# A change to a kernel

A Trainium2 kernel in raw Bass. Each change is traced through the code before it is run; then its result is given, and at the end why.

## The inputs

The reference program's inputs, by name, type and shape:

~~~text
x: float32 [16, 256, 128]
ctx_1024: float32 [16, 64, 128]
L0_xattn_Wq: float32 [128, 128]
L0_xattn_bq: float32 [128]
L0_xattn_Wk: float32 [128, 128]
L0_xattn_bk: float32 [128]
L0_xattn_Wv: float32 [128, 128]
L0_xattn_bv: float32 [128]
L0_xattn_Wo: float32 [128, 128]
L0_xattn_bo: float32 [128]
L0_ffn_Wr: float32 [128, 8]
L0_ffn_br: float32 [8]
L0_ffn_W1: float32 [8, 128, 512]
L0_ffn_b1: float32 [8, 512]
L0_ffn_W2: float32 [8, 512, 128]
L0_ffn_b2: float32 [8, 128]
~~~

## The kernel

This version passes the check below. Parts that the changes do not touch are left out, as marked.

~~~python
import numpy as np
import concourse.bass as bass
from concourse import mybir
from contextlib import ExitStack
F32 = mybir.dt.float32
F32R = mybir.dt.float32r
U32 = mybir.dt.uint32
ALU = mybir.AluOpType
ACT = mybir.ActivationFunctionType
AX_X = mybir.AxisListType.X
P = 128
# ... lines 12 to 20 stand in the diff
    COL[_name] = (_at, _at + _w)
    _at += _w
CONST_W = _at
FIRST_W = COL["wv_t"][0]
def xattn_moe_kernel(nc, x, ctx_t, consts, experts, out):
    B, TOK, D = x.shape
    KEYS = ctx_t.shape[2] // 2
    QT = TOK // P
    HD = D // HEADS
# ... lines 30 to 32 left out
    HALF = P // 2
    GROUPS = 4
    PAIRS = HEADS // 2
    SCALE = 1.0 / float(np.sqrt(np.float32(HD)))
    assert D == P and QT == 2 and 2 * KEYS == P and HD == 8 and SLOTS == 4 and B == 16
    with ExitStack() as ctx:
        def sb(name, shape, dt=F32):
            return ctx.enter_context(nc.sbuf_tensor(name, shape, dt))
        def psum(name):
            return ctx.enter_context(nc.psum_tensor(name, [P, 2, TOK], F32))
        def sem(name):
            return ctx.enter_context(nc.semaphore(name))
        cst = sb("cst", [P, CONST_W])
# ... lines 46 to 68 stand in the diff
        negmax_t = sb("negmax_t", [HEADS, 2, TOK], F32R)
        probs_t = sb("probs_t", [P, PAIRS, TOK])
# ... lines 71 to 75 left out
        x_bo = sb("x_bo", [P, 2, QT, D])
        x1 = sb("x1", [P, 2, QT, D])
        x1_b2 = sb("x1_b2", [P, QT, D])
        xn2 = sb("xn2", [P, 2, QT, D])
        xn2_t = sb("xn2_t", [P, 2, TOK])
# ... lines 81 to 84 left out
        EW = F + FC + F + D
        ew = sb("ew", [P, 2, EW])
        hid_t = sb("hid_t", [P, FC, TOK])
# ... lines 88 to 95 stand in the diff
        def const_col(name, k):
            a = COL[name][0] + k
            return cst[:, a:a + 1]
        def b1_of(par, c):
            return ew[:, par, F + c:F + c + 1]
        def w2_of(par, c):
            return ew[:, par, F + FC + c * D:F + FC + (c + 1) * D]
        def b2_of(par):
            return ew[:, par, F + FC + F:EW]
# ... lines 105 to 116 stand in the diff
        up_in = [sem(f"up_in{k}") for k in range(2)]
        down_in = [sem(f"down_in{k}") for k in range(2)]
        y_out = [sem(f"y_out{k}") for k in range(2)]
        numer_in = sem("numer_in")
        denom_in = sem("denom_in")
# ... lines 122 to 127 stand in the diff
        max_done = sem("max_done")
        qlo_done = sem("qlo_done")
# ... lines 130 to 132 left out
        st2_done = sem("st2_done")
        route_done = sem("route_done")
        top_done = sem("top_done")
# ... lines 136 to 141 stand in the diff
        hid_done = sem("hid_done")
        exp_done = sem("exp_done")
        heads_out = sem("heads_out")
        xn2t_done = sem("xn2t_done")
        k_proj = sem("k_proj")
        v_proj = sem("v_proj")
        tr1_done = sem("tr1_done")
        q_proj = sem("q_proj")
        smax_done = sem("smax_done")
        tmax_done = sem("tmax_done")
# ... lines 152 to 155 left out
        logit_done = sem("logit_done")
# ... lines 157 to 169 stand in the diff
        attn_done = sem("attn_done")
        xbo_done = sem("xbo_done")
        x1b2_done = sem("x1b2_done")
        STEPS = range(-3, B + 6)
        def live(n):
            return 0 <= n < B
        def group_of(n):
            return 0 if n < 4 else 1 if n < 10 else 2
        block = ctx.enter_context(nc.Block())
        @block.sync
        def _(sp):
            def load_x(k):
# ... lines 182 to 197 stand in the diff
                if n == 0:
                    sp.wait_ge(qzero_done, 1)
                if n >= 2:
                    sp.wait_ge(s_done, GROUPS * (n - 1))
                for row in (0, 2):
                    sp.dma_start(q_stack[row::4, par].bitcast(F32), q_parts[:, par, 0, :].bitcast(F32)
                                 ).then_inc(qstack_in[par], 16)
                sp.wait_ge(qlo_done, n + 1)
                sp.dma_start(q_stack[1::4, par].bitcast(F32), q_parts[:, par, 1, :].bitcast(F32)
                             ).then_inc(qstack_in[par], 16)
            def stack_max(n):
                par = n % 2
                sp.wait_ge(maxt_done, n + 1)
                if n >= 2:
                    sp.wait_ge(s_done, GROUPS * (n - 1))
                sp.dma_start(q_stack[3::32, par].bitcast(F32), negmax_t[:, par, :].bitcast(F32)
                             ).then_inc(max_in[par], 16)
            def split_heads(n):
                sp.wait_ge(heads_out, n + 1)
                if n >= 1:
                    sp.wait_ge(inv_done, n)
                sp.dma_start(denom[:], heads_sb[1::2]).then_inc(denom_in, 16)
                if n >= 1:
                    sp.wait_ge(attn_done, n)
                sp.dma_start(numer[:], heads_sb[0::2]).then_inc(numer_in, 16)
            def load_expert(n):
                par = n % 2
                sp.wait_ge(id_done, n + 1)
                if n >= 2:
                    sp.wait_ge(down_done, n - 1)
                    sp.wait_ge(x1b2_done, n - 1)
# ... lines 229 to 232 left out
            def store_y(n):
                par = n % 2
                sp.wait_ge(y_done, n + 1)
                sp.dma_start(out[n:n + 1].rearrange("b (p q) d -> p (b q d)", q=QT),
                             y_sb[:, par].rearrange("p q d -> p (q d)")).then_inc(y_out[par], 16)
            for t in STEPS:
# ... lines 239 to 252 left out
                if t == 0:
                    stack_k(1, 4, B, len(KPIECES))
                    load_x(3)
            for par in range(2):
                sp.wait_ge(y_out[par], 16 * (B // 2))
        @block.gpsimd
# ... lines 259 to 300 stand in the diff
                nc.gpsimd.tensor_scalar(k_diag[:, :, a:b, h, :],
                                        k_stack[:, :, a * KEYS:b * KEYS].rearrange("p s (b k) -> p s b k", k=KEYS),
                                        const_col("half_mask", h), const_col("max_rows", h), ALU.mult, ALU.add
                                        ).then_inc(kdiag_done, 1)
            def one_columns():
                nc.gpsimd.tensor_copy(v_all[:, :, :, :, 1].rearrange("p b c r -> p (b c) r"),
                                      const("key_ones").unsqueeze(1).to_broadcast([P, B * PAIRS, 2 * HD])
# ... lines 308 to 314 left out
            def normalise_heads(n):
# ... lines 316 to 319 left out
                nc.gpsimd.tensor_tensor(attn_t[:], numer[:], inv_sum[:], ALU.mult).then_inc(attn_done, 1)
            def add_b2(n):
                par = n % 2
                pool.wait_ge(down_in[par], 16 * (n // 2 + 1))
                if n >= 1:
# ... lines 325 to 377 stand in the diff
                if n >= 2:
                    act.wait_ge(qstack_in[par], 48 * (n // 2))
                    act.wait_ge(smax_done, 4 * (n - 1))
                nc.scalar.activation(q_parts[:, par, 0, :], bank_q[:, 1, :], ACT.Identity,
                                     bias=const("bq_col")).then_inc(qhi_done, 1)
            def exp_group(n, g):
                act.wait_ge(s_done, GROUPS * n + g + 1)
                if g == 0 and n >= 1:
                    act.wait_ge(pv_done, n)
                nc.scalar.activation(probs_t[:, 2 * g:2 * g + 2, :], SCORE_BANK[g][:], ACT.Exp,
                                     scale=SCALE).then_inc(exp_done, 1)
            def copy_heads(n):
# ... lines 390 to 393 left out
                nc.scalar.copy(heads_sb[:], bank_g[:]).then_inc(heads_out, 1)
            def xn2_transposed(n):
                par = n % 2
                act.wait_ge(tr2_done, n + 1)
# ... lines 398 to 416 stand in the diff
                    act.wait_ge(up_in[par], 16 * (n // 2 + 1))
                    if n >= 1:
                        act.wait_ge(down_done, n)
                for c in (2 * half, 2 * half + 1):
                    act.wait_ge(up_done, 2 * n + half + 1)
# ... lines 422 to 452 stand in the diff
            pe.wait_ge(cst_in[0], 16)
# ... lines 454 to 463 stand in the diff
                mm.then_inc(v_proj, 1)
# ... lines 465 to 490 stand in the diff
                    tile, a = c % 4, c // 4
                    mm = nc.tensor.matmul(bank_g[32 * tile:32 * (tile + 1), a, :],
                                          v_all[:, n, c].rearrange("p r k -> p (r k)"), probs_t[:, c, :],
                                          start=True, stop=True, tile_position=(0, 32 * tile))
                mm.then_inc(pv_done, 1)
            def logits(n):
                par = n % 2
                pe.wait_ge(xn2t_done, n + 1)
                if live(n + 4):
                    pe.wait_ge(qlo_done, n + 5)
                if n >= 1:
                    pe.wait_ge(route_done, n)
                nc.tensor.matmul(bank_q[0:1, 0, 0:NE], tok_sum[:, par:par + 1], const("wr"),
                                 start=True, stop=True).then_inc(logit_done, 1)
            def scores_t(n):
# ... lines 506 to 522 stand in the diff
                                mm.then_inc(s_done, 1)
            def project_o(n):
                pe.wait_ge(attn_done, n + 1)
                if live(n + 1):
                    pe.wait_ge(heads_out, n + 2)
                elif live(n - 3):
                    pe.wait_ge(y_done, n - 2)
                for q in range(QT):
                    mm = nc.tensor.matmul(bank_g[:, 0, q * P:(q + 1) * P], attn_t[:, q * P:(q + 1) * P],
                                          const("wo_t"), start=True, stop=True)
# ... lines 533 to 570 stand in the diff
                    pe.wait_ge(down_in[par], 16 * (n // 2 + 1))
                    if live(n + 2):
                        pe.wait_ge(x1_done, n + 3)
                    elif n >= 1:
                        pe.wait_ge(y_done, n)
                pe.wait_ge(hid_done, 4 * n + 2 * half + 2)
                for c in (2 * half, 2 * half + 1):
                    for q in range(QT):
                        mm = nc.tensor.matmul(bank_g[:, 0, q * P:(q + 1) * P], hid_t[:, c, q * P:(q + 1) * P],
                                              w2_of(par, c), start=(c == 0 and q == 0), stop=(c == FC - 1),
                                              skip_group_check=True)
                if half == 1:
                    mm.then_inc(down_done, 1)
# ... lines 584 to 595 stand in the diff
                    scores_for_max(t)
# ... lines 597 to 602 left out
                if live(t - 3):
# ... lines 604 to 664 stand in the diff
                dve.wait_ge(x1b2_done, n + 1)
                if n >= 2:
# ... lines 667 to 680 stand in the diff
                if n >= 1:
                    dve.wait_ge(id_done, n)
                nc.vector.scalar_tensor_tensor(out=route[:], in0=bank_q[0:1, 0, 0:NE], scalar=1.0 / TOK,
                                               in1=const("br_row")[0:1], op0=ALU.mult, op1=ALU.add
# ... lines 685 to 692 left out
            def add_x1(n):
# ... lines 694 to 698 left out
                nc.vector.tensor_tensor(x1[:, par], bank_g[:, 0, :].rearrange("p (q d) -> p q d", q=QT),
                                        x_bo[:, par], ALU.add).then_inc(x1_done, 1)
            def stats2_of(n):
                par = n % 2
                dve.wait_ge(x1_done, n + 1)
                for q in range(QT):
                    st = nc.vector.bn_stats(stats2[:, par, q, :], x1[:, par, q, :])
                st.then_inc(st2_raw, 1)
                dve.wait_ge(st2_raw, n + 1)
                if n >= 2:
                    dve.wait_ge(xn2_done, QT * (n - 1))
                for q in range(QT):
                    st = nc.vector.bn_aggr(mv2[:, par, q, :], stats2[:, par, q, :])
                st.then_inc(st2_done, 1)
            def stats1_of(n):
                par = n % 2
                for k, first in enumerate(XLOADS[:-1]):
                    if n == first:
                        dve.wait_ge(x_in[k], 16)
                for q in range(QT):
# ... lines 719 to 728 stand in the diff
                dve.wait_ge(qhi_done, n + 1)
                if n >= 2:
                    dve.wait_ge(qstack_in[par], 48 * (n // 2))
                nc.vector.scalar_tensor_tensor(
                    out=q_parts[:, par, 1, :], in0=bank_q[:, 1, :], scalar=const("bq_col"),
                    in1=q_parts[:, par, 0, :].bitcast(F32), op0=ALU.add, op1=ALU.subtract
                ).then_inc(qlo_done, 1)
            def invert_sums(n):
                dve.wait_ge(denom_in, 16 * (n + 1))
                if n >= 1:
# ... lines 739 to 776 stand in the diff
    from concourse.bass_utils import run_bass_kernel_spmd as _run
    a = {k: np.asarray(v) for k, v in inputs.items()}
    x, ctx = a["x"], a["ctx_1024"]
    B, TOK, D = x.shape
    KEYS = ctx.shape[1]
    W1, W2 = a["L0_ffn_W1"], a["L0_ffn_W2"]
    NE, _, F = W1.shape
    HD = D // HEADS
    f32 = np.float32
# ... lines 786 to 788 left out
    value_order = by_slot.transpose(2, 0, 3, 1, 4).reshape(D)
    out_order = by_slot.transpose(0, 3, 1, 4, 2).reshape(D)
    parts = {name: np.zeros((P, b - a_), f32) for name, (a_, b) in COL.items()}
    parts["ident"][:] = np.eye(P, dtype=f32)
    parts["wq_t"][:] = a["L0_xattn_Wq"].T[:, rows_of]
    parts["wk_t"][:] = a["L0_xattn_Wk"].T[:, rows_of]
    parts["wv_t"][:] = a["L0_xattn_Wv"].T[:, value_order]
    parts["wo_t"][:] = a["L0_xattn_Wo"].T[out_order]
    parts["bo_row"][:] = a["L0_xattn_bo"][None]
    parts["wr"][:] = a["L0_ffn_Wr"]
    parts["br_row"][:] = a["L0_ffn_br"][None]
    parts["bq_col"][:, 0] = a["L0_xattn_bq"][rows_of]
# ... lines 801 to 814 stand in the diff
        a["L0_ffn_b1"].reshape(NE, F // P, P).transpose(0, 2, 1),
        W2.reshape(NE, F // P, P, D).transpose(0, 2, 1, 3).reshape(NE, P, F // P * D),
        np.broadcast_to(a["L0_ffn_b2"][:, None, :], (NE, P, D)),
    ], axis=2)
    arrays = {"x": x, "ctx_t": np.concatenate([ctx, ctx], axis=1).transpose(0, 2, 1), "consts": consts, "experts": experts}
    nc = _bacc.Bacc("TRN2", target_bir_lowering=False, num_devices=1)
    in_map, args = {}, []
    for name in _ARGS:
        v = np.ascontiguousarray(arrays[name])
# ... lines 824 to 829 left out
~~~

## The check

Each version is built for the chip and then run in the instruction-level simulator with its race detector on. The run must end, and the outputs must be finite and agree with the reference within bounds. A version can fail by a data race, a semaphore race, a deadlock, NaN or inf, wrong values, a read of memory that it has not written, or a refusal by the build. The simulator fills memory that was never written with NaN and refuses most reads of bytes that still belong to an earlier tile.

## Change 1, to the kernel above

~~~diff
--- before.py
+++ after.py
@@ -12,9 +12,9 @@
 HEADS = 16
 SLOTS = 4
 EPS = 1e-5
-_WIDTHS = [("ident", P), ("wq_t", P), ("wk_t", P), ("wr", 8), ("bq_col", 1), ("bk_col", 1), ("head_mask", 8),
+_WIDTHS = [("ident", P), ("wq_t", P), ("wk_t", P), ("wr", 8), ("bq_col", 1), ("bk_col", 1), ("head_mask", SLOTS),
            ("half_mask", 2), ("max_rows", 2), ("key_mask", 2), ("key_ones", 16), ("wv_t", P), ("wo_t", P),
-           ("bv_row", 4 * P), ("bo_row", P), ("br_row", 8)]
+           ("bv_row", P), ("bo_row", P), ("br_row", 8)]
 COL = {}
 _at = 0
 for _name, _w in _WIDTHS:
@@ -46,23 +46,26 @@
         ctx_sb = sb("ctx_sb", [P, B, 2 * KEYS])
         x_sb = sb("x_sb", [P, B, QT, D])
         minus_half = sb("minus_half", [P, QT])
+        minus_one = sb("minus_one", [P, QT])
         eps_sb = sb("eps_sb", [P, QT])
         table_in = sb("table_in", [P, QT])
         stats1 = sb("stats1", [P, 2, QT, 6])
-        mv1 = sb("mv1", [P, 2, QT, 2])
-        rstd1 = sb("rstd1", [P, 2, QT, 1])
-        ve1 = sb("ve1", [P, 2, QT, 1])
+        mv1 = sb("mv1", [P, B, QT, 2])
+        rstd1 = sb("rstd1", [P, B, QT, 1])
+        ve1 = sb("ve1", [P, B, QT, 1])
+        nm1 = sb("nm1", [P, B, QT, 1])
+        shift1 = sb("shift1", [P, B, QT, 1])
         stats2 = sb("stats2", [P, 2, QT, 6])
         mv2 = sb("mv2", [P, 2, QT, 2])
         rstd2 = sb("rstd2", [P, 2, QT, 1])
         ve2 = sb("ve2", [P, 2, QT, 1])
-        xn1 = sb("xn1", [P, 2, QT, D])
+        xn1 = sb("xn1", [P, B, QT, D])
         xn1_t = sb("xn1_t", [P, TOK])
         q_parts = sb("q_parts", [P, 2, 2, TOK], F32R)
         q_stack = sb("q_stack", [P, 2, SLOTS, TOK], F32R)
         k_parts = sb("k_parts", [P, 2, B * KEYS], F32R)
         k_stack = sb("k_stack", [P, SLOTS, B * KEYS])
-        k_all = sb("k_all", [P, 2 * SLOTS, B * KEYS], F32R)
+        k_all = sb("k_all", [P, SLOTS, B * KEYS], F32R)
         k_diag = sb("k_diag", [P, SLOTS, B, 2, KEYS], F32R)
         v_all = sb("v_all", [P, B, PAIRS, 2 * HD, 2])
         negmax = sb("negmax", [P, 2, QT, HEADS])
@@ -88,8 +91,8 @@
         y_sb = sb("y_sb", [P, 2, QT, D])
         bank_a, bank_b, bank_c, bank_d, bank_e, bank_f, bank_g, bank_q = [psum(f"bank_{k}") for k in "abcdefgq"]
         MAX_BANK = [bank_a, bank_b, bank_c, bank_d]
-        SCORE_BANK = [bank_a, bank_b, bank_e, bank_f]
-        UP_BANK = [bank_a, bank_b]
+        SCORE_BANK = [bank_e, bank_f, bank_a, bank_b]
+        UP_BANK = [bank_c, bank_d]
         def const(name):
             a, b = COL[name]
             return cst[:, a:b]
@@ -105,12 +108,14 @@
         def flat(bank):
             return bank.rearrange("p a t -> p (a t)")
         XLOADS = [0, 1, 4, 10, B]
-        KPIECES = [(0, 4, flat(bank_e)), (4, 12, flat(bank_f)), (12, B, flat(bank_g))]
-        V_BANKS = [bank_e, bank_g, bank_f, bank_g]
+        KPIECES = [(0, 4, flat(bank_g)), (4, 12, flat(bank_c)), (12, B, flat(bank_d))]
+        V_BANKS = [bank_c, bank_d, bank_c, bank_d]
         KGROUPS = [(0, 4), (4, 10), (10, B)]
+        AHEAD = {-3: (0,), -2: (1,), -1: (2, 3), 1: (4, 5), 2: (6, 7), 3: (8, 9), 4: (10, 11), 5: (12, 13), 6: (14, 15)}
+        ON_DVE = 2
         x_in = [sem(f"x_in{k}") for k in range(len(XLOADS) - 1)]
         cst_in = [sem(f"cst_in{k}") for k in range(2)]
-        ctx_in = [sem(f"ctx_in{k}") for k in range(2)]
+        ctx_in = [sem(f"ctx_in{k}") for k in range(3)]
         kstack_in = [sem(f"kstack_in{k}") for k in range(2)]
         qstack_in = [sem(f"qstack_in{k}") for k in range(2)]
         max_in = [sem(f"max_in{k}") for k in range(2)]
@@ -122,6 +127,8 @@
         qzero_done = sem("qzero_done")
         klo_done = sem("klo_done")
         kall_dve = sem("kall_dve")
+        kzero_dve = sem("kzero_dve")
+        xn1_dve = sem("xn1_dve")
         v_ready = sem("v_ready")
         st1_raw = sem("st1_raw")
         st1_done = sem("st1_done")
@@ -136,6 +143,9 @@
         id_done = sem("id_done")
         y_done = sem("y_done")
         khi_done = sem("khi_done")
+        kall_act = sem("kall_act")
+        kdiag_act = sem("kdiag_act")
+        xn1_act = sem("xn1_act")
         xn1t_done = sem("xn1t_done")
         qhi_done = sem("qhi_done")
         maxt_done = sem("maxt_done")
@@ -157,13 +167,13 @@
         up_done = sem("up_done")
         down_done = sem("down_done")
         half_set = sem("half_set")
-        kzero_done = sem("kzero_done")
-        kall_pool = sem("kall_pool")
+        kzero_pool = sem("kzero_pool")
+        nm1_done = sem("nm1_done")
+        shift1_done = sem("shift1_done")
         kdiag_done = sem("kdiag_done")
         vones_done = sem("vones_done")
         ve1_done = sem("ve1_done")
         rstd1_done = sem("rstd1_done")
-        xn1_done = sem("xn1_done")
         ve2_done = sem("ve2_done")
         rstd2_done = sem("rstd2_done")
         xn2_done = sem("xn2_done")
@@ -182,16 +192,21 @@
                 a, b = XLOADS[k], XLOADS[k + 1]
                 sp.dma_start(x_sb[:, a:b], x[a:b].rearrange("b (p q) d -> p b q d", q=QT)).then_inc(x_in[k], 16)
             load_x(0)
-            sp.dma_start(ctx_sb[:, 0:4], ctx_t[0:4].rearrange("b p k -> p b k")).then_inc(ctx_in[0], 16)
+            sp.dma_start(ctx_sb[:, 0:4, 0:KEYS], ctx_t[0:4, :, 0:KEYS].rearrange("b p k -> p b k")
+                         ).then_inc(ctx_in[0], 16)
             load_x(1)
             def stack_k(part, a, b, pieces):
                 cols = slice(a * KEYS, b * KEYS)
-                sp.wait_ge(kzero_done, part + 1)
+                if part == 0:
+                    sp.wait_ge(kzero_dve, 1)
+                else:
+                    sp.wait_ge(kzero_pool, 1)
                 sp.wait_ge(khi_done, pieces)
+                for row in range(2):
+                    sp.dma_start(k_stack[row::4, :, cols], k_parts[:, 0, cols].bitcast(F32)
+                                 ).then_inc(kstack_in[part], 16)
                 sp.wait_ge(klo_done, pieces)
-                for row, src in enumerate((0, 0, 1)):
-                    sp.dma_start(k_stack[row::4, :, cols], k_parts[:, src, cols].bitcast(F32)
-                                 ).then_inc(kstack_in[part], 16)
+                sp.dma_start(k_stack[2::4, :, cols], k_parts[:, 1, cols].bitcast(F32)).then_inc(kstack_in[part], 16)
             def stack_q(n):
                 par = n % 2
                 sp.wait_ge(qhi_done, n + 1)
@@ -259,42 +274,35 @@
         def _(pool):
             nc.gpsimd.memset(minus_half[:], -0.5).then_inc(half_set, 1)
             nc.gpsimd.memset(eps_sb[:], EPS).then_inc(half_set, 1)
-            nc.gpsimd.memset(k_stack[:, :, 0:4 * KEYS], 0.0).then_inc(kzero_done, 1)
-            nc.gpsimd.memset(k_stack[:, :, 4 * KEYS:], 0.0).then_inc(kzero_done, 1)
-            def rsqrt(n, mv, ve, rstd, st_done, ve_done, rstd_done):
-                par = n % 2
-                pool.wait_ge(st_done, n + 1)
-                nc.gpsimd.tensor_tensor(ve[:, par], mv[:, par, :, 1:2], eps_sb[:].unsqueeze(2), ALU.add
-                                        ).then_inc(ve_done, 1)
-                pool.wait_ge(ve_done, n + 1)
-                nc.gpsimd.tensor_tensor(rstd[:, par], ve[:, par], minus_half[:].unsqueeze(2), ALU.pow
-                                        ).then_inc(rstd_done, 1)
-                pool.wait_ge(rstd_done, n + 1)
-            def norm1(n):
-                par = n % 2
-                rsqrt(n, mv1, ve1, rstd1, st1_done, ve1_done, rstd1_done)
-                if n >= 2:
-                    pool.wait_ge(tr1_done, n - 1)
-                for q in range(QT):
-                    nc.gpsimd.tensor_scalar(xn1[:, par, q, :], x_sb[:, n, q, :], mv1[:, par, q, 0:1],
-                                            rstd1[:, par, q, :], ALU.subtract, ALU.mult).then_inc(xn1_done, 1)
+            nc.gpsimd.memset(minus_one[:], -1.0).then_inc(half_set, 1)
+            nc.gpsimd.memset(k_stack[:, :, 4 * KEYS:], 0.0).then_inc(kzero_pool, 1)
+            def scale1(n):
+                pool.wait_ge(st1_done, n + 1)
+                nc.gpsimd.tensor_tensor(ve1[:, n], mv1[:, n, :, 1:2], eps_sb[:].unsqueeze(2), ALU.add
+                                        ).then_inc(ve1_done, 1)
+                pool.wait_ge(ve1_done, n + 1)
+                nc.gpsimd.tensor_tensor(rstd1[:, n], ve1[:, n], minus_half[:].unsqueeze(2), ALU.pow
+                                        ).then_inc(rstd1_done, 1)
+                if n >= ON_DVE:
+                    nc.gpsimd.tensor_tensor(nm1[:, n], mv1[:, n, :, 0:1], minus_one[:].unsqueeze(2), ALU.mult
+                                            ).then_inc(nm1_done, 1)
+                    pool.wait_ge(nm1_done, n + 1 - ON_DVE)
+                    pool.wait_ge(rstd1_done, n + 1)
+                    nc.gpsimd.tensor_tensor(shift1[:, n], nm1[:, n], rstd1[:, n], ALU.mult).then_inc(shift1_done, 1)
             def norm2(n):
                 par = n % 2
-                rsqrt(n, mv2, ve2, rstd2, st2_done, ve2_done, rstd2_done)
+                pool.wait_ge(st2_done, n + 1)
+                nc.gpsimd.tensor_tensor(ve2[:, par], mv2[:, par, :, 1:2], eps_sb[:].unsqueeze(2), ALU.add
+                                        ).then_inc(ve2_done, 1)
+                pool.wait_ge(ve2_done, n + 1)
+                nc.gpsimd.tensor_tensor(rstd2[:, par], ve2[:, par], minus_half[:].unsqueeze(2), ALU.pow
+                                        ).then_inc(rstd2_done, 1)
+                pool.wait_ge(rstd2_done, n + 1)
                 if n >= 2:
                     pool.wait_ge(tr2_done, n - 1)
                 for q in range(QT):
                     nc.gpsimd.tensor_scalar(xn2[:, par, q, :], x1[:, par, q, :], mv2[:, par, q, 0:1],
                                             rstd2[:, par, q, :], ALU.subtract, ALU.mult).then_inc(xn2_done, 1)
-            def place_k(group, heads):
-                a, b = KGROUPS[group]
-                cols = slice(a * KEYS, b * KEYS)
-                pool.wait_ge(khi_done, 1 if group == 0 else len(KPIECES))
-                for m in heads:
-                    st = nc.gpsimd.tensor_scalar(k_all[:, m, cols], k_parts[:, 0, cols].bitcast(F32),
-                                                 const_col("head_mask", m), None, ALU.mult)
-                if m == 2 * SLOTS - 1:
-                    st.then_inc(kall_pool, 1)
             def diag_k(group, h):
                 a, b = KGROUPS[group]
                 pool.wait_ge(kstack_in[min(group, 1)], 16 * 3)
@@ -325,53 +333,60 @@
                     pool.wait_ge(y_done, n)
                 nc.gpsimd.tensor_tensor(x1_b2[:], x1[:, par], b2_of(par).unsqueeze(1).to_broadcast([P, QT, D]),
                                         ALU.add).then_inc(x1b2_done, 1)
-            pool.wait_ge(half_set, 2)
+            pool.wait_ge(half_set, 3)
             for t in STEPS:
                 if live(t - 3):
                     add_bo(t - 3)
                     normalise_heads(t - 3)
                 if live(t - 5):
                     add_b2(t - 5)
-                if live(t + 2):
-                    norm1(t + 2)
-                if t == -1:
-                    pool.wait_ge(cst_in[0], 16)
+                if t == 0:
                     pool.wait_ge(cst_in[1], 16)
-                    place_k(0, range(4, 8))
-                if t == 0:
                     diag_k(0, 0)
-                    diag_k(0, 1)
                     one_columns()
-                if t == 1:
-                    place_k(1, range(8))
+                if live(t - 3):
+                    norm2(t - 3)
+                for n in AHEAD.get(t, ()):
+                    scale1(n)
                 if t == 2:
                     diag_k(1, 0)
-                if live(t - 3):
-                    norm2(t - 3)
-                if t == 3:
                     diag_k(1, 1)
-                if t == 4:
-                    place_k(2, range(4))
                 if t == 5:
-                    place_k(2, range(4, 8))
+                    diag_k(2, 0)
                 if t == 6:
-                    diag_k(2, 0)
-                if t == 7:
                     diag_k(2, 1)
         @block.scalar
         def _(act):
             act.dma_start(cst[:, 0:FIRST_W], consts[:, 0:FIRST_W]).then_inc(cst_in[0], 16)
             act.dma_start(cst[:, FIRST_W:], consts[:, FIRST_W:]).then_inc(cst_in[1], 16)
             act.dma_start(ctx_sb[:, 4:], ctx_t[4:].rearrange("b p k -> p b k")).then_inc(ctx_in[1], 16)
+            act.dma_start(ctx_sb[:, 0:4, KEYS:], ctx_t[0:4, :, KEYS:].rearrange("b p k -> p b k")
+                          ).then_inc(ctx_in[2], 16)
             act.wait_ge(half_set, 1)
             nc.scalar.activation(table_in[:], minus_half[:], ACT.Exp)
-            def high_k(pieces):
-                for c in pieces:
-                    a, b, bank = KPIECES[c]
-                    act.wait_ge(k_proj, c + 1)
-                    nc.scalar.activation(k_parts[:, 0, a * KEYS:b * KEYS],
-                                         bank[:, 0:(b - a) * KEYS], ACT.Identity,
-                                         bias=const("bk_col")).then_inc(khi_done, 1)
+            def high_k(c):
+                a, b, bank = KPIECES[c]
+                act.wait_ge(k_proj, c + 1)
+                nc.scalar.activation(k_parts[:, 0, a * KEYS:b * KEYS], bank[:, 0:(b - a) * KEYS], ACT.Identity,
+                                     bias=const("bk_col")).then_inc(khi_done, 1)
+            def place_k(group):
+                a, b = KGROUPS[group]
+                cols = slice(a * KEYS, b * KEYS)
+                act.wait_ge(khi_done, (1, 3, 3)[group])
+                nc.scalar.activation(k_all[:, 3, cols], k_parts[:, 0, cols].bitcast(F32), ACT.Copy,
+                                     scale=const_col("head_mask", 3)).then_inc(kall_act, 1)
+            def diag_k():
+                a, b = KGROUPS[0]
+                act.wait_ge(kstack_in[0], 16 * 3)
+                nc.scalar.activation(k_diag[:, :, a:b, 1, :],
+                                     k_stack[:, :, a * KEYS:b * KEYS].rearrange("p s (b k) -> p s b k", k=KEYS),
+                                     ACT.Identity, scale=const_col("half_mask", 1), bias=const_col("max_rows", 1)
+                                     ).then_inc(kdiag_act, 1)
+            def normalise_x(n):
+                act.wait_ge(shift1_done, n + 1 - ON_DVE)
+                for q in range(QT):
+                    nc.scalar.activation(xn1[:, n, q, :], x_sb[:, n, q, :], ACT.Identity, bias=shift1[:, n, q, :],
+                                         scale=rstd1[:, n, q, :]).then_inc(xn1_act, 1)
             def high_q(n):
                 par = n % 2
                 act.wait_ge(q_proj, n + 1)
@@ -398,19 +413,19 @@
                 if n >= 2:
                     act.wait_ge(up_done, 2 * (n - 1))
                     act.wait_ge(logit_done, n - 1)
-                nc.scalar.activation(xn2_t[:, par, :], bank_e[:, 0, :], ACT.Identity,
+                nc.scalar.activation(xn2_t[:, par, :], bank_f[:, 0, :], ACT.Identity,
                                      accum_out=tok_sum[:, par:par + 1]).then_inc(xn2t_done, 1)
             def max_transposed(n):
                 par = n % 2
                 act.wait_ge(tmax_done, n + 1)
                 if n >= 2:
                     act.wait_ge(max_in[par], 16 * (n // 2))
-                nc.scalar.copy(negmax_t[:, par, :], bank_d[0:HEADS, 0, :]).then_inc(maxt_done, 1)
+                nc.scalar.copy(negmax_t[:, par, :], bank_f[0:HEADS, 0, :]).then_inc(maxt_done, 1)
             def xn1_transposed(n):
                 act.wait_ge(tr1_done, n + 1)
                 if n >= 1:
                     act.wait_ge(q_proj, n)
-                nc.scalar.copy(xn1_t[:], bank_c[:, 0, :]).then_inc(xn1t_done, 1)
+                nc.scalar.copy(xn1_t[:], bank_e[:, 0, :]).then_inc(xn1t_done, 1)
             def relu(n, half):
                 par = n % 2
                 if half == 0:
@@ -422,31 +437,37 @@
                     nc.scalar.activation(hid_t[:, c, :], UP_BANK[half][:, c % 2, :], ACT.Relu,
                                          bias=b1_of(par, c)).then_inc(hid_done, 1)
             for t in STEPS:
+                if t == -2:
+                    high_k(0)
                 if live(t - 2):
                     copy_heads(t - 2)
                 if live(t - 1):
-                    exp_group(t - 1, 0)
-                    exp_group(t - 1, 1)
+                    for g in range(GROUPS):
+                        exp_group(t - 1, g)
                 if live(t + 1):
                     high_q(t + 1)
+                if live(t):
+                    max_transposed(t)
                 if t == 0:
-                    high_k([1, 2])
-                if live(t - 1):
-                    exp_group(t - 1, 2)
+                    diag_k()
+                    high_k(1)
+                    high_k(2)
                 if live(t - 5):
                     relu(t - 5, 0)
-                if live(t):
-                    max_transposed(t)
-                if live(t - 5):
                     relu(t - 5, 1)
-                if live(t - 1):
-                    exp_group(t - 1, 3)
                 if live(t + 2):
                     xn1_transposed(t + 2)
+                if t == -2:
+                    place_k(0)
+                if t == 1:
+                    place_k(1)
+                if t == 3:
+                    place_k(2)
+                for n in AHEAD.get(t, ()):
+                    if n >= ON_DVE:
+                        normalise_x(n)
                 if live(t - 3):
                     xn2_transposed(t - 3)
-                if t == -2:
-                    high_k([0])
         @block.tensor
         def _(pe):
             ident = const("ident")
@@ -454,10 +475,16 @@
             def project_k(c):
                 a, b, bank = KPIECES[c]
                 pe.wait_ge(ctx_in[min(c, 1)], 16)
+                if c >= 1:
+                    pe.wait_ge(max_done, 2 + c)
                 nc.tensor.matmul(bank[:, 0:(b - a) * KEYS], const("wk_t"), ctx_sb[:, a:b, 0:KEYS],
                                  start=True, stop=True).then_inc(k_proj, 1)
             def project_v(quarter):
                 bank = flat(V_BANKS[quarter])
+                pe.wait_ge(max_done, 4 * (quarter // 2 + 1) + 3 + quarter % 2)
+                if quarter == 0:
+                    pe.wait_ge(cst_in[1], 16)
+                    pe.wait_ge(ctx_in[2], 16)
                 for k in range(4):
                     mm = nc.tensor.matmul(bank[:, k * D:(k + 1) * D], ctx_sb[:, 4 * quarter + k, :],
                                           const("wv_t"), start=True, stop=True)
@@ -465,26 +492,38 @@
             def scores_for_max(n):
                 par = n % 2
                 pe.wait_ge(qhi_done, n + 1)
-                pe.wait_ge(kall_dve, 1)
-                pe.wait_ge(kall_pool, group_of(n) + 1)
-                if n >= 2:
-                    pe.wait_ge(exp_done, GROUPS * (n - 2) + 2)
-                pe.wait_ge(xn1t_done, min(n + 2, B))
-                if n >= 1:
-                    pe.wait_ge(maxt_done, n)
-                for q in range(QT):
-                    for i in range(2):
-                        rows = slice(HALF * i, HALF * (i + 1))
-                        nc.tensor.matmul(flat(MAX_BANK[2 * q + i]), q_parts[rows, par, 0, q * P:(q + 1) * P],
-                                         k_all[rows, :, n * KEYS:(n + 1) * KEYS], start=True, stop=True
-                                         ).then_inc(smax_done, 1)
+                pe.wait_ge(kall_dve, group_of(n) + 1)
+                pe.wait_ge(kall_act, group_of(n) + 1)
+                if n >= 1:
+                    pe.wait_ge(max_done, 4 * n)
+                if n == 1:
+                    pe.wait_ge(klo_done, 3)
+                if n == 2:
+                    pe.wait_ge(v_ready, 2 * 4)
+                if n == 3:
+                    pe.wait_ge(v_ready, 4 * 4)
+                if n >= 2:
+                    pe.wait_ge(exp_done, GROUPS * (n - 1))
+                if n >= 6:
+                    pe.wait_ge(hid_done, 4 * (n - 5))
+                for q in range(QT):
+                    for tile in range(4):
+                        rows = slice(32 * tile, 32 * (tile + 1))
+                        mm = nc.tensor.matmul(MAX_BANK[tile][:, q, :], q_parts[rows, par, 0, q * P:(q + 1) * P],
+                                              k_all[rows, :, n * KEYS:(n + 1) * KEYS], start=True, stop=True,
+                                              tile_position=(32 * tile, 0))
+                mm.then_inc(smax_done, 1)
             def heads_product(n):
                 if live(n - 4):
                     pe.wait_ge(y_done, n - 3)
                 elif live(n - 2):
                     pe.wait_ge(x1_done, n - 1)
+                if n >= 1:
+                    pe.wait_ge(heads_out, n)
+                if n % 4 == 0:
+                    pe.wait_ge(v_ready, n + 4)
                 if n == 0:
-                    pe.wait_ge(v_ready, 8)
+                    pe.wait_ge(klo_done, 1)
                     pe.wait_ge(vones_done, 1)
                 pe.wait_ge(exp_done, GROUPS * (n + 1))
                 for c in range(PAIRS):
@@ -506,17 +545,19 @@
                 par = n % 2
                 pe.wait_ge(qstack_in[par], 48 * (n // 2 + 1))
                 pe.wait_ge(max_in[par], 16 * (n // 2 + 1))
-                pe.wait_ge(kdiag_done, 2 * (group_of(n) + 1))
-                if n == 0:
-                    pe.wait_ge(v_ready, 6)
-                if live(n + 1):
-                    pe.wait_ge(max_done, 4 * (n + 1) + 2)
-                for part in range(2):
+                pe.wait_ge(kdiag_done, (1, 3, 5)[group_of(n)])
+                pe.wait_ge(kdiag_act, 1)
+                pe.wait_ge(xn1t_done, min(n + 3, B))
+                for shalf in range(2):
+                    if shalf == 0 and n >= 3:
+                        pe.wait_ge(xn2t_done, n - 2)
+                    if shalf == 1 and live(n + 1):
+                        pe.wait_ge(max_done, 4 * (n + 1) + 2)
                     for low in range(2):
                         for i in range(2):
                             rows = slice(HALF * i, HALF * (i + 1))
-                            slot = 2 * part + low
-                            mm = nc.tensor.matmul(SCORE_BANK[2 * part + i][:, low, :],
+                            slot = 2 * shalf + low
+                            mm = nc.tensor.matmul(SCORE_BANK[2 * shalf + i][:, low, :],
                                                   k_diag[rows, slot, n].rearrange("p h k -> p (h k)"),
                                                   q_stack[rows, par, slot, :], start=True, stop=True)
                             if low == 1:
@@ -533,38 +574,44 @@
                 mm.then_inc(o_proj, 1)
             def project_q(n):
                 pe.wait_ge(xn1t_done, n + 1)
+                if n >= 1:
+                    pe.wait_ge(qlo_done, n)
                 if live(n - 5):
                     pe.wait_ge(route_done, n - 4)
-                elif n >= 1:
-                    pe.wait_ge(qlo_done, n)
                 nc.tensor.matmul(bank_q[:, 1, :], const("wq_t"), xn1_t[:], start=True, stop=True
                                  ).then_inc(q_proj, 1)
+            def transpose_max(n):
+                par = n % 2
+                pe.wait_ge(max_done, 4 * (n + 1))
+                if n >= 1:
+                    pe.wait_ge(exp_done, GROUPS * (n - 1) + 2)
+                for q in range(QT):
+                    mm = nc.tensor.transpose(bank_f[0:HEADS, 0, q * P:(q + 1) * P], negmax[:, par, q, :], ident)
+                mm.then_inc(tmax_done, 1)
             def up(n, half):
                 par = n % 2
                 if half == 0:
                     pe.wait_ge(up_in[par], 16 * (n // 2 + 1))
-                if live(n + 4):
-                    pe.wait_ge(exp_done, GROUPS * (n + 4) + half + 1)
+                if live(n + 5):
+                    pe.wait_ge(max_done, 4 * (n + 5) + 3 + half)
+                elif n >= 1:
+                    pe.wait_ge(hid_done, 4 * (n - 1) + 2 * half + 2)
                 for c in (2 * half, 2 * half + 1):
                     mm = nc.tensor.matmul(UP_BANK[half][:, c % 2, :], ew[:, par, c * P:(c + 1) * P],
                                           xn2_t[:, par, :], start=True, stop=True)
                 mm.then_inc(up_done, 1)
             def transpose1(n):
-                par = n % 2
-                pe.wait_ge(xn1_done, QT * (n + 1))
-                if live(n - 2):
-                    pe.wait_ge(max_done, 4 * (n - 2) + 3)
-                elif n >= 1:
+                if n < ON_DVE:
+                    pe.wait_ge(xn1_dve, QT * (n + 1))
+                else:
+                    pe.wait_ge(xn1_act, QT * (n + 1 - ON_DVE))
+                if live(n - 3):
+                    pe.wait_ge(exp_done, GROUPS * (n - 3) + 1)
+                if n >= 1:
                     pe.wait_ge(xn1t_done, n)
                 for q in range(QT):
-                    mm = nc.tensor.transpose(bank_c[:, 0, q * P:(q + 1) * P], xn1[:, par, q, :], ident)
+                    mm = nc.tensor.transpose(bank_e[:, 0, q * P:(q + 1) * P], xn1[:, n, q, :], ident)
                 mm.then_inc(tr1_done, 1)
-            def transpose_max(n):
-                par = n % 2
-                pe.wait_ge(max_done, 4 * (n + 1))
-                for q in range(QT):
-                    mm = nc.tensor.transpose(bank_d[0:HEADS, 0, q * P:(q + 1) * P], negmax[:, par, q, :], ident)
-                mm.then_inc(tmax_done, 1)
             def down(n, half):
                 par = n % 2
                 if half == 0:
@@ -584,12 +631,14 @@
             def transpose2(n):
                 par = n % 2
                 pe.wait_ge(xn2_done, QT * (n + 1))
-                if live(n + 2):
-                    pe.wait_ge(exp_done, GROUPS * (n + 2) + 3)
-                elif n >= 1:
+                if live(n + 3):
+                    pe.wait_ge(maxt_done, n + 4)
+                elif live(n + 2):
+                    pe.wait_ge(exp_done, GROUPS * (n + 2) + 2)
+                else:
                     pe.wait_ge(xn2t_done, n)
                 for q in range(QT):
-                    mm = nc.tensor.transpose(bank_e[:, 0, q * P:(q + 1) * P], xn2[:, par, q, :], ident)
+                    mm = nc.tensor.transpose(bank_f[:, 0, q * P:(q + 1) * P], xn2[:, par, q, :], ident)
                 mm.then_inc(tr2_done, 1)
             for t in STEPS:
                 if live(t):
@@ -604,61 +653,63 @@
                     project_o(t - 3)
                 if live(t + 1):
                     project_q(t + 1)
-                if t == 0:
-                    project_k(1)
-                    project_k(2)
-                if live(t - 5):
-                    up(t - 5, 0)
-                if live(t + 2):
-                    transpose1(t + 2)
                 if t == -2:
                     project_k(0)
                 if live(t):
                     transpose_max(t)
+                if live(t - 5):
+                    up(t - 5, 0)
+                    up(t - 5, 1)
+                if live(t + 2):
+                    transpose1(t + 2)
                 if t == 0:
-                    pe.wait_ge(cst_in[1], 16)
-                    pe.wait_ge(klo_done, 1)
+                    project_k(1)
+                    project_k(2)
+                if t == 1:
                     project_v(0)
-                    pe.wait_ge(klo_done, 3)
                     project_v(1)
+                if t == 2:
                     project_v(2)
-                if t == 1:
-                    pe.wait_ge(v_ready, 4)
                     project_v(3)
                 if live(t - 5):
-                    up(t - 5, 1)
                     down(t - 5, 0)
                     down(t - 5, 1)
                 if live(t - 3):
                     transpose2(t - 3)
         @block.vector
         def _(dve):
+            nc.vector.memset(k_stack[:, :, 0:4 * KEYS], 0.0).then_inc(kzero_dve, 1)
             nc.vector.memset(q_stack[:].bitcast(F32), 0.0).then_inc(qzero_done, 1)
-            def low_k(pieces):
-                for c in pieces:
-                    b0, b1, bank = KPIECES[c]
-                    cols = slice(b0 * KEYS, b1 * KEYS)
-                    dve.wait_ge(khi_done, c + 1)
-                    nc.vector.scalar_tensor_tensor(
-                        out=k_parts[:, 1, cols], in0=bank[:, 0:(b1 - b0) * KEYS], scalar=const("bk_col"),
-                        in1=k_parts[:, 0, cols].bitcast(F32), op0=ALU.add, op1=ALU.subtract).then_inc(klo_done, 1)
-            def place_k(heads):
-                a, b = KGROUPS[0]
+            def low_k(c):
+                b0, b1, bank = KPIECES[c]
+                cols = slice(b0 * KEYS, b1 * KEYS)
+                dve.wait_ge(khi_done, c + 1)
+                nc.vector.scalar_tensor_tensor(
+                    out=k_parts[:, 1, cols], in0=bank[:, 0:(b1 - b0) * KEYS], scalar=const("bk_col"),
+                    in1=k_parts[:, 0, cols].bitcast(F32), op0=ALU.add, op1=ALU.subtract).then_inc(klo_done, 1)
+            def place_k(group):
+                a, b = KGROUPS[group]
                 cols = slice(a * KEYS, b * KEYS)
-                for m in heads:
+                dve.wait_ge(khi_done, (1, 3, 3)[group])
+                for m in range(3):
                     st = nc.vector.tensor_scalar(k_all[:, m, cols], k_parts[:, 0, cols].bitcast(F32),
                                                  const_col("head_mask", m), None, ALU.mult)
                 st.then_inc(kall_dve, 1)
             def v_of(quarter):
                 dve.wait_ge(v_proj, quarter + 1)
-                bank = flat(V_BANKS[quarter]).rearrange("p (c h d) -> p c h d", c=4 * PAIRS, h=2)
-                bias = const("bv_row").rearrange("p (c h d) -> p c h d", c=4 * PAIRS, h=2)
-                mine = v_all[:, 4 * quarter:4 * (quarter + 1)].rearrange("p b c r k -> p (b c) r k")
-                for h in range(2):
-                    nc.vector.scalar_tensor_tensor(
-                        out=mine[:, :, HD * h:HD * (h + 1), 0], in0=bank[:, :, h, :],
-                        scalar=const_col("key_mask", h), in1=bias[:, :, h, :],
-                        op0=ALU.mult, op1=ALU.add).then_inc(v_ready, 1)
+                bias = const("bv_row").rearrange("p (c h d) -> p c h d", c=PAIRS, h=2)
+                for k in range(4):
+                    bank = flat(V_BANKS[quarter])[:, k * D:(k + 1) * D].rearrange("p (c h d) -> p c h d", c=PAIRS, h=2)
+                    for h in range(2):
+                        st = nc.vector.scalar_tensor_tensor(
+                            out=v_all[:, 4 * quarter + k, :, HD * h:HD * (h + 1), 0], in0=bank[:, :, h, :],
+                            scalar=const_col("key_mask", h), in1=bias[:, :, h, :], op0=ALU.mult, op1=ALU.add)
+                    st.then_inc(v_ready, 1)
+            def normalise_x(n):
+                dve.wait_ge(rstd1_done, n + 1)
+                for q in range(QT):
+                    nc.vector.tensor_scalar(xn1[:, n, q, :], x_sb[:, n, q, :], mv1[:, n, q, 0:1],
+                                            rstd1[:, n, q, :], ALU.subtract, ALU.mult).then_inc(xn1_dve, 1)
             def add_y(n):
                 par = n % 2
                 dve.wait_ge(down_done, n + 1)
@@ -667,14 +718,15 @@
                     dve.wait_ge(y_out[par], 16 * (n // 2))
                 nc.vector.tensor_tensor(y_sb[:, par], bank_g[:, 0, :].rearrange("p (q d) -> p q d", q=QT),
                                         x1_b2[:], ALU.add).then_inc(y_done, 1)
-            def reduce_max(n, q):
-                par = n % 2
-                if q == 0 and n >= 2:
-                    dve.wait_ge(tmax_done, n - 1)
-                for i in range(2):
-                    dve.wait_ge(smax_done, 4 * n + 2 * q + i + 1)
-                    nc.vector.tensor_reduce(negmax[:, par, q, i * 8:(i + 1) * 8],
-                                            flat(MAX_BANK[2 * q + i]).rearrange("p (h k) -> p h k", k=KEYS),
+            def reduce_max(n, tiles):
+                par = n % 2
+                if tiles[0] == 0:
+                    dve.wait_ge(smax_done, n + 1)
+                    if n >= 2:
+                        dve.wait_ge(tmax_done, n - 1)
+                for tile in tiles:
+                    nc.vector.tensor_reduce(negmax[:, par, :, SLOTS * tile:SLOTS * (tile + 1)],
+                                            MAX_BANK[tile][:].rearrange("p q (s k) -> p q s k", k=KEYS),
                                             AX_X, ALU.max, negate=True).then_inc(max_done, 1)
             def route_logits(n):
                 dve.wait_ge(logit_done, n + 1)
@@ -719,10 +771,8 @@
                     st = nc.vector.bn_stats(stats1[:, par, q, :], x_sb[:, n, q, :])
                 st.then_inc(st1_raw, 1)
                 dve.wait_ge(st1_raw, n + 1)
-                if n >= 2:
-                    dve.wait_ge(xn1_done, QT * (n - 1))
-                for q in range(QT):
-                    st = nc.vector.bn_aggr(mv1[:, par, q, :], stats1[:, par, q, :])
+                for q in range(QT):
+                    st = nc.vector.bn_aggr(mv1[:, n, q, :], stats1[:, par, q, :])
                 st.then_inc(st1_done, 1)
             def low_q(n):
                 par = n % 2
@@ -739,38 +789,44 @@
                     dve.wait_ge(attn_done, n)
                 nc.vector.reciprocal(inv_sum[:], denom[:]).then_inc(inv_done, 1)
             for t in STEPS:
+                if t == -2:
+                    dve.wait_ge(cst_in[0], 16)
+                    dve.wait_ge(cst_in[1], 16)
+                    place_k(0)
+                    low_k(0)
                 if live(t - 6):
                     add_y(t - 6)
                 if live(t):
-                    reduce_max(t, 0)
+                    reduce_max(t, (0, 1))
                 if live(t - 4):
                     route_logits(t - 4)
                 if live(t):
-                    reduce_max(t, 1)
+                    reduce_max(t, (2, 3))
                 if live(t - 4):
                     route_best(t - 4)
                 if live(t - 3):
                     add_x1(t - 3)
+                    stats2_of(t - 3)
                 if live(t + 1):
                     low_q(t + 1)
                 if t == 0:
-                    low_k([1, 2])
-                    for quarter in range(3):
-                        v_of(quarter)
+                    low_k(1)
+                    low_k(2)
                 if t == 1:
+                    v_of(0)
+                    v_of(1)
+                    place_k(1)
+                if t == 2:
+                    v_of(2)
                     v_of(3)
-                if live(t - 3):
-                    stats2_of(t - 3)
-                if live(t + 3):
-                    stats1_of(t + 3)
+                if t == 4:
+                    place_k(2)
+                for n in AHEAD.get(t, ()):
+                    stats1_of(n)
+                    if n < ON_DVE:
+                        normalise_x(n)
                 if live(t - 2):
                     invert_sums(t - 2)
-                if t == -2:
-                    dve.wait_ge(cst_in[0], 16)
-                    dve.wait_ge(cst_in[1], 16)
-                    low_k([0])
-                if t == -1:
-                    place_k(range(4))
 _ARGS = ["x", "ctx_t", "consts", "experts"]
 def kernel(**inputs):
     import concourse.bacc as _bacc
@@ -801,14 +857,14 @@
     parts["bk_col"][:, 0] = a["L0_xattn_bk"][rows_of]
     row = np.arange(P)
     h_of, s_of = (row // 32) % 2, row % SLOTS
-    parts["head_mask"][:] = (SLOTS * h_of + s_of)[:, None] == np.arange(2 * SLOTS)[None]
+    parts["head_mask"][:] = s_of[:, None] == np.arange(SLOTS)[None]
     parts["half_mask"][:] = h_of[:, None] == np.arange(2)[None]
     parts["max_rows"][:] = (h_of[:, None] == np.arange(2)[None]) & ((row % 32) == 3)[:, None]
     key_half = row // KEYS
     parts["key_mask"][:] = key_half[:, None] == np.arange(2)[None]
     parts["key_ones"][:] = key_half[:, None] == (np.arange(2 * HD) // HD)[None]
-    parts["bv_row"][:] = np.tile(np.where(key_half[:, None] == ((np.arange(D) // HD) % 2)[None],
-                                          a["L0_xattn_bv"][value_order][None], 0.0), (1, 4))
+    parts["bv_row"][:] = np.where(key_half[:, None] == ((np.arange(D) // HD) % 2)[None],
+                                  a["L0_xattn_bv"][value_order][None], 0.0)
     consts = np.concatenate([parts[name] for name in COL], axis=1)
     experts = np.concatenate([
         W1,
~~~

### Trace

1. The diff, in order.
- Constants: `head_mask` 8 to SLOTS columns, `bv_row` 4*P to P.
- SBUF: `mv1`, `rstd1`, `ve1`, `xn1` go from 2 to B slots; `nm1`, `shift1`, `minus_one` are new; `k_all` shrinks to SLOTS.
- Banks: SCORE_BANK becomes e, f, a, b; UP_BANK c, d; K pieces g, c, d; V banks c, d.
- `AHEAD`, `ON_DVE`, a third `ctx_in`, and semaphores `kzero_dve`, `xn1_dve`, `kall_act`, `kdiag_act`, `xn1_act`, `kzero_pool`, `nm1_done`, `shift1_done`.
- SP: split context load, `stack_k` waits.
- Pool: `scale1`, `norm2`, `diag_k` order; `place_k` removed.
- ACT: `place_k`, `diag_k`, `normalise_x`, new step order.
- PE: `scores_for_max` with four row tiles and one `smax_done` increment; changed waits in `project_k`, `project_v`, `heads_product`, `scores_t`, `project_q`, `transpose_max`, `up`, `transpose1`, `transpose2`.
- DVE: `place_k` by group, `v_of` per batch, `normalise_x`, `reduce_max` by tiles.
- Host: masks and bias to match.

2. Constants and head order. KEYS is 64 and TOK 256. Tile `i` covers rows 32i to 32i+31, four slots by `s_of`, so head column `SLOTS * tile + s` equals the old `8*i + 4*h + s`. `k_all[rows, :, ...]` gives 4*64 = 256 columns, half of a 2 KiB bank. The layout agrees.

3. Removed pool wait. `pool.wait_ge(cst_in[0], 16)` went, yet `diag_k` reads `half_mask` from the first part. It waits `kstack_in[0]` at 48; those DMAs follow `klo_done`, and DVE waits `cst_in[0]` before `low_k(0)`. `one_columns` comes after it on the pool. The mask is therefore loaded.

4. Statistics. `scale1(2)` waits `st1_done` 3, then `ve1_done` 3, then `nm1_done` 1 and `rstd1_done` 3 before `shift1`. ACT waits `shift1_done` 1 for n=2, and `transpose1(2)` waits `xn1_act` 2. At t=2, could `bn_stats(7)` overwrite `stats1[:, 1]` before `bn_aggr(5)` has read it? `low_q(3)` on DVE waits `qhi_done` 4, and ACT had waited `shift1_done` 4 for n=5 at t=1, which follows `st1_done` 6. The reuse is ordered.

5. K and V in banks c and d. `project_k(1)` waits `max_done` 3 and `project_k(2)` 4, the reductions of tiles 2 and 3 for n=0. `scores_for_max(1)` waits `klo_done` 3. `project_v(0)` waits 7, and `project_v(2)` 11, each the right tile of n=1 and n=2. `v_of` increments four times per quarter; n=2 waits 8 and n=3 waits 16. `heads_product` waits 4, 8, 12, 16 at n = 0, 4, 8, 12. These counts match.

6. Banks e, f, a, b. `transpose1(n)` waits `exp_done` `4*(n-3)+1`; `scores_t(n)` waits `xn1t_done` n+3, so bank e alternates. On f, `transpose_max(n)` waits two exps of n-1, `transpose2(n)` waits `maxt_done` n+4, and `scores_t` waits `xn2t_done` n-2. For a and b, `scores_t(n)` waits `max_done` `4*(n+1)+2`, and `scores_for_max(n)` waits `exp_done` `4*(n-1)`. No overlap appears.

7. Row tiles. Can two row tiles meet in one bank? Each `tile` writes only `MAX_BANK[tile]`, and between two TensorE writes the collision that the Trainium skill's PSUM page names is that of different row tiles of one tiling mode in one bank and quadrant at the same time. One increment on the last matmul suffices, as the TensorE page states that matmuls complete in program order across tiles.

8. `smax_done`. Formerly `.then_inc(smax_done, 1)` stood on each of four matmuls, so the count rose by 4 per n. Now `mm.then_inc(smax_done, 1)` follows both loops: the count is 1 after n=0, 2 after n=1, 16 after n=15. Who waits on it? `reduce_max` was adapted: `dve.wait_ge(smax_done, n + 1)`. The other reader is in `high_q`, whose head is the last context of its hunk. The lines that follow, printed with the base kernel and lying between hunks, are untouched: `if n >= 2:`, `act.wait_ge(qstack_in[par], 48 * (n // 2))`, `act.wait_ge(smax_done, 4 * (n - 1))`.

9. Running `high_q`. n=0 at t=-1 and n=1 at t=0 skip the wait. n=2 runs at t=1 and needs `smax_done` >= 4. By then PE has issued `scores_for_max(0)` and `scores_for_max(1)`, so the value can be at most 2. The fourth increment belongs to `scores_for_max(3)`.

10. Can PE run ahead to supply it? `scores_for_max(2)` begins with `pe.wait_ge(qhi_done, n + 1)`, that is 3. `qhi_done` is incremented only by the activation in `high_q`, after the blocked wait; n=0 and n=1 give 2. So ACT waits for `smax_done` 4, which needs n=2 and n=3 on PE, and PE cannot start n=2 until ACT finishes `high_q(2)`. No other printed line increments `smax_done`. The cycle holds on any schedule, provided everything before t=1 gets through.

11. Reaching t=1. At t=-2 `project_k(0)` feeds `high_k(0)`, DVE then places and lowers K, and `transpose1(0)` waits `xn1_dve` 2 from t=-3. At t=0 `max_transposed(0)` precedes ACT's `diag_k`, which waits three DMAs released by `klo_done` 1; `project_k(1)` then feeds `high_k(1)`. At t=1 `scores_t(0)` needs `kdiag_done` 1, `kdiag_act` 1, `xn1t_done` 3 and `max_done` 6, all obtainable, so the four exps of n=0 can run and ACT arrives at `high_q(2)`. The PE lines between `scores_for_max` and `project_o` are left out; their order cannot add an increment to `smax_done`.

12. Remaining places. `up` waits `max_done` `4*(n+5)+3+half`, and `scores_for_max(n)` waits `hid_done` `4*(n-5)`, which agree. ACT's Copy with a per-partition scale is within what the ScalarE page describes.

13. Weighing. The bank reuse and the new normalisation path close. The stale factor of four in `high_q` is certain on every schedule and is met at t=1, before any output is stored. The forecast is that ACT and PE wait on each other for ever, starting with n=2.

Verdict before the run: it deadlocks (chance of passing: 3 in 100).

### Result

The version deadlocked.

~~~text
DeadlockException: Deadlock detected!
simulate(): machine quiescent with 10 timeline(s) still parked — deadlock:
  Core 0: ACT waits for PE, PE waits for ACT.
  Core 0: ACT is stuck at I-1124 (Activation, kernel.py:396): smax_done (Sem156) is 2 and must be >= 4. PE I-1821 (Matmult, kernel.py:512) would add 1, but comes 10 instructions after I-1811, where PE is stuck; 13 more instructions would add to it.
  Core 0: PE is stuck at I-1811 (EventSemaphore, just before kernel.py:512): qhi_done (Sem146) is 2 and must be >= 3. ACT I-1124 (Activation, kernel.py:396) would add 1, but ACT is stuck at it; 13 more instructions would add to it.
  Core 0: SP is stuck at I-83 (DMACopy, kernel.py:228): maxt_done (Sem147) is 1 and must be >= 2. ACT I-1126 (TensorCopy, kernel.py:423) would add 1, but comes 1 instruction after I-1124, where ACT is stuck; 14 more instructions would add to it.
  Core 0: PL is stuck at I-706 (TensorTensor, kernel.py:281): st1_done (Sem130) is 4 and must be >= 5. DVE I-3158 (BNStatsAggregate, kernel.py:775) would add 1, but comes 24 instructions after I-3129, where DVE is stuck; 11 more instructions would add to it.
  Core 0: DVE is stuck at I-3129 (EventSemaphore, just
~~~

## Trying a fix

Steps 8 to 10 found it: ACT's line wants `smax_done` 4 and holds 2; PE's wants `qhi_done` 3 and holds 2. `high_q(n)` must wait only for `scores_for_max(n - 2)`, which is count n - 1. No other printed `smax_done` wait keeps the old factor.

~~~diff
--- before.py
+++ after.py
@@ -393,5 +393,5 @@
                 if n >= 2:
                     act.wait_ge(qstack_in[par], 48 * (n // 2))
-                    act.wait_ge(smax_done, 4 * (n - 1))
+                    act.wait_ge(smax_done, n - 1)
                 nc.scalar.activation(q_parts[:, par, 0, :], bank_q[:, 1, :], ACT.Identity,
                                      bias=const("bq_col")).then_inc(qhi_done, 1)
~~~

For n = 2 ACT needs `smax_done` 1, already given by `scores_for_max(0)`, so `qhi_done` reaches 3 and PE goes on. The count n - 1 still guards the same half of `q_parts` against overwriting. The risk is a second fault from t = 1 on, in the shared banks or the `stats1` reuse, which the deadlock hid. The printed waits for those seem to close, so a pass is likely. Chance of passing: 82 in 100.

The patched version passed the check.

The run confirms that the new count lets the batches finish with agreeing outputs and no reported race; the patched version was not run on a chip. The patch cures the fault. It gives up no overlap and no part of the change, since ACT still waits for the last read of the `q_parts` half it overwrites. PE's single increment stays as the change made it, and no other printed wait needs mending.

## Why change 1 failed

The deciding rule, that a wait must count the increments actually issued, comes from the code. Before the change, four increments per batch gave 4 * (n - 1) after batch n-2, which protected `q_parts[:, par, 0, :]` until `scores_for_max(n - 2)` had read it. On a chip (not run) the same cycle would hang: the skill page on hangs names unsatisfiable semaphore waits as a usual cause.

The trace in hindsight. The forecast of a deadlock was right, and steps 8 to 10 decided it.

Step 11 is false in "three DMAs released by `klo_done` 1". In `stack_k` the loop `for row in range(2)` issues two of them after the waits on `kzero_dve` and `khi_done`, and only the third follows `sp.wait_ge(klo_done, pieces)`. Step 3 has the same slip in "those DMAs follow `klo_done`": only the third does, but the wait for 48 needs that one too, so the mask is still loaded. The finding does not depend on either.

The first run settles step 11's doubt whether t=1 is reached. That step leaned on left-out PE lines, which include the call of `scores_t`. That run stopped too early to test the bank reuse at later batches in steps 5 and 6. The patched version ran through all of them and passed, which bears out those steps in the simulator.

To carry over. When a change alters how many increments a semaphore gets, as by merging several into one, recompute the threshold of every wait on that name, including waits on other engines in lines the diff leaves alone.
